# A change to a kernel

A Trainium2 kernel in raw Bass. Each change is traced through the code before it is run; then its result is given, and at the end why.

## The inputs

From the reference program:

~~~python
kernel_name = 'mk_decoder_preln_d2_seqx_r4_218c71'
~~~

The reference program's inputs, by name, type and shape:

~~~text
x: float32 [16, 256, 256]
ctx_1024: float32 [16, 256, 256]
fside_Bx1xSxS2_0: float32 [16, 1, 256, 256]
L0_attn_Wq: float32 [16, 256, 64]
L0_attn_Wk: float32 [16, 256, 64]
L0_attn_Wv: float32 [16, 256, 64]
L0_attn_Wo: float32 [16, 64, 256]
L0_attn_bq: float32 [16, 64]
L0_attn_bk: float32 [16, 64]
L0_attn_bv: float32 [16, 64]
L0_attn_bo: float32 [256]
L0_xattn_Wq: float32 [1024, 256]
L0_xattn_Wk: float32 [1024, 256]
L0_xattn_Wv: float32 [1024, 256]
L0_xattn_Wo: float32 [256, 1024]
L0_ffn_norm_weight: float32 [256]
L0_ffn_gate_w: float32 [8, 256]
L0_ffn_w1: float32 [8, 512, 256]
L0_ffn_b1: float32 [8, 512]
L0_ffn_w2: float32 [8, 256, 512]
L0_ffn_b2: float32 [8, 256]
L1_attn_w_qkv: float32 [768, 256]
L1_attn_w_out: float32 [256, 256]
L1_xattn_Wq: float32 [256, 256]
L1_xattn_bq: float32 [256]
L1_xattn_Wk: float32 [256, 256]
L1_xattn_bk: float32 [256]
L1_xattn_Wv: float32 [256, 256]
L1_xattn_bv: float32 [256]
L1_ffn_w_q: float32 [256, 512]
L1_ffn_w_k: float32 [256, 512]
L1_ffn_w_gate: float32 [256, 64]
L1_ffn_value_experts: float32 [8, 8, 256, 64]
L1_ffn_output_experts: float32 [8, 8, 64, 256]
~~~

## The kernel

This version passes the check below. Parts that the changes do not touch are left out, as marked.

~~~python
from contextlib import ExitStack
import concourse.bass as bass
from concourse import mybir
ALU = mybir.AluOpType
ACT = mybir.ActivationFunctionType
F32 = mybir.dt.float32
F32R = mybir.dt.float32r
U32 = mybir.dt.uint32
X = mybir.AxisListType.X
P = 128
D = 256
DC = D // P
S = 256
ST = S // P
B = 16
TILES = B * ST
X_PARTS = 8
MEASURED = TILES // X_PARTS
# ... lines 19 to 39 left out
    at = back % steps
# ... lines 41 to 43 left out
        if n < 0 or n >= B * steps:
            return None
        return n, at, b - over
    return b * steps + back, at, (b - over if over else b)
PIECE = 1024
# ... lines 49 to 67 stand in the diff
        self.load(eng, self.STAGES, len(self.list))
# ... lines 69 to 76 stand in the diff
            nc.vector.tensor_tensor(self.list[n][1], self.whole(n), self.list[n][0].bitcast(F32),
                                    ALU.subtract).then_inc(self.split, 1)
def product3(nc, out, stationary, moving, start, stop, **kw):
    (sh, sl), (mh, ml) = stationary, moving
# ... lines 81 to 86 left out
def constants(nc, c, pieces, load_first):
    with nc.semaphore("s_zero") as filled, nc.semaphore("s_const") as const_ready, \
            nc.semaphore("s_stats") as stats, nc.sbuf_tensor("bn_first", [P, MEASURED, 6], F32) as bn_all, \
            nc.sbuf_tensor("spare_first", [P, 1], F32) as spare, nc.Block() as block:
        c.spent += [filled, const_ready, stats]
        @block.gpsimd
        def _(pool):
# ... lines 94 to 100 left out
            nc.gpsimd.affine_select(out=c.ident[:], in_=c.ident[:], compare_op=ALU.not_equal, fill=1.0,
                                    base=0, pattern=[[-1, P]], channel_multiplier=1).then_inc(const_ready, 1)
            for mask, fill in ((c.causal, NEG_L0), (c.causal_min, NEG_MIN)):
                nc.gpsimd.affine_select(out=mask[:, P:], in_=mask[:, P:], compare_op=ALU.is_ge, fill=fill,
                                        base=0, pattern=[[-1, P]], channel_multiplier=1).then_inc(const_ready, 1)
            ready = 3
            for mask, width in ((c.half, 64), (c.head16, 16), (c.head16k, 16)):
                n = P // width
                nc.gpsimd.affine_select(out=mask[:], in_=mask[:], compare_op=ALU.is_ge, fill=0.0, base=0,
                                        pattern=[[-width, n]], channel_multiplier=1).then_inc(const_ready, 1)
                ready += 1
                pool.wait_ge(const_ready, ready)
                nc.gpsimd.affine_select(out=mask[:], in_=mask[:], compare_op=ALU.is_ge, fill=0.0, base=width - 1,
                                        pattern=[[width, n]], channel_multiplier=-1).then_inc(const_ready, 1)
# ... lines 115 to 128 left out
        def _(dve):
            nc.vector.memset(c.eps[:], LN_EPS).then_inc(c.begun, 1)
            for n in range(MEASURED):
                if n % (TILES // X_PARTS) == 0:
                    dve.wait_ge(c.x_in[n // (TILES // X_PARTS)], 16)
# ... lines 134 to 140 left out
def batch_stats(nc, dve, c, stats, b, bn=None, mv2=None):
# ... lines 142 to 147 left out
        last = nc.vector.bn_stats(bn[:, i, :], c.x[:, bass.ds(b * ST + i, 1), :].rearrange("p a d -> p (a d)"))
# ... lines 149 to 152 left out
        last = nc.vector.bn_aggr(mv2[:, i, :], bn[:, i, :])
    last.then_inc(stats, 1)
    dve.wait_ge(stats, 3 * b + 2)
    nc.vector.tensor_scalar(c.mv[:, bass.ds(b * ST, ST), :].rearrange("p a d -> p (a d)"),
                            mv2[:].rearrange("p a d -> p (a d)"), 1.0, None, ALU.mult).then_inc(stats, 1)
def attention(nc, c, tag, pieces, w, load_next, cross=False, causal=False, bias=None, bo=None):
# ... lines 159 to 163 left out
    with ExitStack() as ctx:
        sb = lambda name, shape, dt=F32: ctx.enter_context(nc.sbuf_tensor(f"{tag}_{name}", shape, dt))
        ps = lambda name: ctx.enter_context(nc.psum_tensor(f"{tag}_{name}", [P, 512], F32))
        def sem(name):
            c.spent.append(ctx.enter_context(nc.semaphore(f"{tag}_{name}")))
            return c.spent[-1]
# ... lines 170 to 230 left out
        def _(sp):
            def context(b):
# ... lines 233 to 235 left out
                sp.dma_start(ctx_stage[:], c.dram["ctxT"][:, bass.ds(b, 1), :, :].rearrange("p a c s -> p (a c) s")).then_inc(ctx_in, 16)
                sp.dma_start(mask_stage[:], c.dram["mask"][:, bass.ds(b, 1), :, :].rearrange("p a c s -> p (a c) s")).then_inc(mask_in, 16)
# ... lines 238 to 249 left out
        def _(pe):
# ... lines 251 to 260 left out
            def project(g, s, b):
# ... lines 262 to 265 left out
                if not late(b, 1):
                    pe.wait_ge(pieces.split, s + 1)
# ... lines 268 to 350 left out
        def _(dve):
# ... lines 352 to 397 left out
            def rest_k(g, s):
                dve.wait_ge(v_ready, g + 1)
                nc.vector.tensor_tensor(kT[1][:, s % 2, :], ps_kv[:, 0:S], kT[0][:, s % 2, :].bitcast(F32),
                                        ALU.subtract).then_inc(k_ready, 1)
            def row_max(g, s, j):
# ... lines 403 to 406 left out
                for i in range(ST):
                    n = (i + 1) * P if causal else S
                    add = c.causal[:, (ST - 1 - i) * P:(ST - 1 - i) * P + n] if causal else mask[:, i, :]
# ... lines 410 to 424 left out
            def rest_z(g, s):
# ... lines 426 to 428 left out
                if bias is not None:
                    nc.vector.scalar_tensor_tensor(zT[1][:, s % 2, :], z, bias["v"][:, s:s + 1], high,
                                                   ALU.add, ALU.subtract).then_inc(zT_ready, 1)
                else:
                    nc.vector.tensor_tensor(zT[1][:, s % 2, :], z, high, ALU.subtract).then_inc(zT_ready, 1)
            def rest_inputs(b):
                flat = lambda t: t[:].rearrange("p c s -> p (c s)")
                dve.wait_ge(xnT_round, b + 1)
                nc.vector.tensor_tensor(flat(xnT[1]), ps_q[:], flat(xnT[0]).bitcast(F32), ALU.subtract).then_inc(xnT_ready, 1)
                if isinstance(b, int) and b == 0 and not cross:
                    pieces.rest(nc, dve, 1, AHEAD)
                if cross:
                    dve.wait_ge(ctx_round, b + 1)
                    nc.vector.tensor_tensor(flat(ctxT[1]), flat(ctx_stage), flat(ctxT[0]).bitcast(F32),
                                            ALU.subtract).then_inc(ctx_ready, 1)
                    if isinstance(b, int) and b == 0:
                        pieces.rest(nc, dve, 1, AHEAD)
            def add_to_x(b):
                dve.wait_ge(projected, PAIRS * b + PAIRS)
                xb = c.x[:, bass.ds(b * ST, ST), :].rearrange("p a d -> p (a d)")
                nc.vector.tensor_tensor(xb, xb, ps_out[:], ALU.add).then_inc(out_read, 1)
            def add_bias(b):
                dve.wait_ge(out_read, b + 1)
                for i in range(ST):
                    xt = c.x[:, bass.ds(b * ST + i, 1), :].rearrange("p a d -> p (a d)")
# ... lines 454 to 503 left out
        def _(act):
            nc.scalar.activation(rstd[:, 0:known], c.mv[:, 0:known, 1:2].rearrange("p a d -> p (a d)"), ACT.Sqrt,
                                 bias=c.eps[:]).then_inc(rstd_s, 1)
            def take_rest():
                act.wait_ge(measured, TILES - MEASURED + 1)
# ... lines 509 to 589 left out
            steps(act, slot)
def routed_experts(nc, c, tag, pieces, w1, w2, gate_w, b1, b2, norm_w, load_next):
    E, HID, FC, TOPS = 8, 512, 4, 2
    NT = -(-(TOPS * TILES + E - 1) // 4) * 4
# ... lines 594 to 599 stand in the diff
        sem = lambda name: c.kept.enter_context(nc.semaphore(f"{tag}_{name}"))
        rstd = sb("rstd", [P, TILES])
        ms = sb("ms", [P, TILES])
        grow = sb("grow", [P, TILES])
        move = sb("move", [P, TILES])
# ... lines 605 to 614 stand in the diff
        top = sb("top", [P, TOPS, TILES], F32, choosing)
        pick = sb("pick", [P, TILES], F32, choosing)
        diff = sb("diff", [P, TILES], F32, choosing)
        ex = sb("ex", [P, TILES], F32, choosing)
        ones_f = eq[:, 0:P // E, :].rearrange("p n e -> p (n e)")
        tri_f = eq[:, P // E:2 * P // E, :].rearrange("p n e -> p (n e)")
# ... lines 621 to 634 stand in the diff
        choosing.close()
        working = ExitStack()
        rows = sb("rows", [P, RR, D], F32, working)
        xT = [sb(f"xT{n}", [P, 2, DC, P], F32R, working) for n in range(2)]
# ... lines 639 to 641 left out
        y = sb("y", [P, RY, D], F32, working)
        working.close()
        ps_x = [ps("ps_x0"), ps("ps_x1")]
        ps_h = [ps("ps_h0"), ps("ps_h1")]
# ... lines 646 to 654 stand in the diff
        tT_ready = sem("tT_ready")
        gated = sem("gated")
        lT_ready = sem("lT_ready")
        l_ps = sem("l_ps")
        made = sem("made")
        made_pool = sem("made_pool")
# ... lines 661 to 668 stand in the diff
        x_ready = sem("x_ready")
        h_ps = sem("h_ps")
        raw_ready = sem("raw_ready")
        ht_ps = sem("ht_ps")
        gelu_done = sem("gelu_done")
        h_round = sem("h_round")
        hT_ready = sem("hT_ready")
# ... lines 676 to 682 stand in the diff
        def all_stored(eng):
            for k in range(RY):
                eng.wait_ge(y_out[k], 16 * len(range(k, NT, RY)))
        def owners(eng):
            eng.wait_ge(made, CHOICES)
            regs = [eng.alloc_register(f"{tag}_owner{n}") for n in range(WORDS)]
            eng.load(regs, owner[0:1, :])
            words = [eng.snap(r, min_val=0, max_val=16 ** PER - 1) for r in regs]
            return regs, lambda n: ((words[n // PER] >> (4 * (n % PER))) & 7).with_bounds(min_val=0, max_val=E - 1)
# ... lines 692 to 724 stand in the diff
            nc.gpsimd.memset(run[1][:, 0:Q // 2, :], 0.0).then_inc(made_pool, 1)
# ... lines 726 to 748 stand in the diff
                nc.gpsimd.tensor_copy(hT[0][:, n % 2], h[:, n % 2]).then_inc(h_round, 1)
        @block.tensor
        def _(pe):
            c.wait_weights(pe, tag)
            def turn_t(b):
                pe.wait_ge(t_ready, b + 1)
# ... lines 755 to 761 left out
            def gates(b):
                pe.wait_ge(tT_ready, b + 1)
                if b == 0:
                    pe.wait_ge(pieces.split, 1)
# ... lines 766 to 782 left out
                if b >= 2:
                    turn_gates(b - 2)
            pe.wait_ge(const_round, 2)
# ... lines 786 to 791 stand in the diff
                pe.wait_ge(rows_in[n % RR], 16 * (n // RR + 1))
                if n >= 2:
                    pe.wait_ge(x_ready, n - 1)
                for dc in range(DC):
                    last = nc.tensor.transpose(ps_x[n % 2][:, dc * P:(dc + 1) * P], rows[:, n % RR, dc * P:(dc + 1) * P], c.ident[:])
                last.then_inc(xT_ps, 1)
            def first(n):
# ... lines 799 to 835 left out
        def _(dve):
# ... lines 837 to 839 left out
            nc.vector.tensor_tensor(ms[:], rstd[:], rstd[:], ALU.mult).then_inc(root, 1)
            dve.wait_ge(root, 4)
            nc.vector.tensor_tensor(ms[:], ms[:], c.mv[:, :, 1:2].rearrange("p a d -> p (a d)"), ALU.mult).then_inc(root, 1)
# ... lines 843 to 845 left out
            nc.vector.tensor_tensor(ms[:], ms[:], rstd[:], ALU.mult).then_inc(root, 1)
            dve.wait_ge(root, 8)
            def normal(n):
                return nc.vector.tensor_scalar(t[:, n % RT, :], xt(n), mean(n), ms[:, n:n + 1], ALU.subtract, ALU.mult)
# ... lines 850 to 855 stand in the diff
            def rest_tT(b):
                dve.wait_ge(tT_round, b + 1)
                for dc in range(DC):
                    last = nc.vector.scalar_tensor_tensor(tT[1][:, b % 2, dc, :], ps_x[b % 2][:, dc * S:(dc + 1) * S], norm_w[:, dc:dc + 1],
                                                          tT[0][:, b % 2, dc, :].bitcast(F32), ALU.mult, ALU.subtract)
# ... lines 861 to 870 left out
            def done(ins):
                nonlocal k
                k += 1
                ins.then_inc(made, 1)
# ... lines 875 to 887 stand in the diff
            best(0)
            done(nc.vector.scalar_tensor_tensor(logits[:], one[:, 0].bitcast(F32), NEG_MIN, logits[:], ALU.mult, ALU.add))
            best(1)
            done(nc.vector.tensor_tensor(diff[:], top[:, 1, :], top[:, 0, :], ALU.subtract))
            dve.wait_ge(counted, 2)
            span = lambda n, shift: flat(run[n][:, Q // 2 - shift:Q // 2 - shift + Q, :])
# ... lines 894 to 901 left out
            done(nc.vector.tensor_reduce(ends[0][:, 4:4 + E], full, X, ALU.add))
            done(nc.vector.tensor_scalar(first_row[:], ends[0][:, 4:4 + E], -1.0, None, ALU.mult))
            shift, side = 1, 0
            while shift < E:
                done(nc.vector.tensor_tensor(ends[1 - side][:, 4:4 + E], ends[side][:, 4:4 + E],
# ... lines 907 to 917 stand in the diff
            done(nc.vector.tensor_tensor(flat(at), span(src, 0), ps_tot[:], ALU.subtract))
            done(nc.vector.tensor_tensor(flat(at), flat(at), ps_pre[:], ALU.add))
# ... lines 920 to 925 stand in the diff
            done(nc.vector.reciprocal(wt[:, 0, :], wt[:, 0, :]))
            done(nc.vector.tensor_tensor(wt[:, 1, :], wt[:, 0, :], ex[:], ALU.mult))
# ... lines 928 to 940 stand in the diff
                for dc in range(DC):
                    last = nc.vector.scalar_tensor_tensor(xT[1][:, n % 2, dc, :], ps_x[n % 2][:, dc * P:(dc + 1) * P], norm_w[:, dc:dc + 1],
                                                          xT[0][:, n % 2, dc, :].bitcast(F32), ALU.mult, ALU.subtract)
# ... lines 944 to 949 left out
            def rest_h(n):
                dve.wait_ge(h_round, n + 1)
                nc.vector.tensor_tensor(hT[1][:, n % 2], h[:, n % 2], hT[0][:, n % 2].bitcast(F32), ALU.subtract).then_inc(hT_ready, 1)
            def take_y(n):
# ... lines 954 to 956 left out
                nc.vector.tensor_tensor(y[:, n % RY, :], ps_y[n % 2][:, 0:D],
                                        b2[:, bass.ds(owner_of(n) * D, D)], ALU.add).then_inc(y_ready, 1)
            rest_x(0)
            for n in range(NT + 3):
                if n >= 3:
                    take_y(n - 3)
                if 2 <= n < NT + 2:
                    rest_h(n - 2)
                if n + 1 < NT:
# ... lines 966 to 971 stand in the diff
        def _(act):
            nc.scalar.activation(rstd[:], c.mv[:, :, 1:2].rearrange("p a d -> p (a d)"), ACT.Sqrt, bias=c.eps[:]).then_inc(root, 1)
            act.wait_ge(root, 5)
# ... lines 975 to 982 left out
            for b in range(B):
                act.wait_ge(tT_ps, b + 1)
                if b >= 2:
                    act.wait_ge(gated, b - 1)
                for dc in range(DC):
                    last = nc.scalar.mul(tT[0][:, b % 2, dc, :], ps_x[b % 2][:, dc * S:(dc + 1) * S], norm_w[:, dc:dc + 1])
# ... lines 989 to 1001 stand in the diff
                if n >= 2:
                    act.wait_ge(h_ps, n - 1)
                for dc in range(DC):
# ... lines 1005 to 1023 left out
def small_heads(nc, c, tag, w_qk, w_v, load_next, softmax, bq=None, bk=None, bv=None, w_out=None):
    TOPS = 2
# ... lines 1026 to 1032 left out
    with ExitStack() as ctx:
        sb = lambda name, shape: ctx.enter_context(nc.sbuf_tensor(f"{tag}_{name}", shape, F32))
        ps = lambda name: ctx.enter_context(nc.psum_tensor(f"{tag}_{name}", [P, 512], F32))
        def sem(name):
            s = ctx.enter_context(nc.semaphore(f"{tag}_{name}"))
            if not softmax:
                c.spent_l1.append(s)
            return s
# ... lines 1041 to 1045 left out
        split = sb("split", [P, 2, S])
# ... lines 1047 to 1113 left out
        def _(sp):
            if not softmax:
                load_next(sp)
            else:
                def batch(b):
                    if late(b, 1):
                        sp.wait_ge(ctx_ready, b)
                    sp.dma_start(ctx_stage[:], c.dram["ctxT"][:, bass.ds(b, 1), :, :].rearrange("p a c s -> p (a c) s")).then_inc(ctx_in, 16)
                def store_x(b):
                    sp.wait_ge(added, STEPS * b + STEPS)
                    sp.dma_start(c.mid[bass.ds(b, 1)].rearrange("b p i d -> p (b i) d"),
                                 c.x[:, bass.ds(b * ST, ST), :]).then_inc(c.mid_out, 16)
# ... lines 1126 to 1134 left out
        if not softmax:
            @block.gpsimd
            def _(pool):
                def make_keep():
                    nc.gpsimd.memset(keep[:], 1.0).then_inc(keep_made, 1)
                    pool.wait_ge(keep_made, 1)
                    for blk in (0, 2):
                        nc.gpsimd.affine_select(out=keep[:, blk * P:(blk + 1) * P], in_=keep[:, blk * P:(blk + 1) * P],
                                                compare_op=ALU.is_ge, fill=0.0, base=0, pattern=[[1, P]],
                                                channel_multiplier=-1).then_inc(keep_made, 1)
# ... lines 1145 to 1152 left out
                def add_experts(b):
                    for i in range(ST):
                        n = b * ST + i
                        xt = c.x[:, n, :]
                        pool.wait_ge(gathered[i], 16 * TOPS * (b + 1))
                        for r in range(TOPS):
                            nc.gpsimd.tensor_scalar(fetched[:, i, r, :], fetched[:, i, r, :], c.wt[:, r, n:n + 1], None,
                                                    ALU.mult).then_inc(weighted, 1)
                        pool.wait_ge(weighted, TOPS * (n - ST) + 1)
                        nc.gpsimd.tensor_tensor(xt, xt, fetched[:, i, 0, :], ALU.add).then_inc(half_sum, 1)
                        pool.wait_ge(weighted, TOPS * (n - ST) + 2)
                        pool.wait_ge(half_sum, n + 1)
                        nc.gpsimd.tensor_tensor(xt, xt, fetched[:, i, 1, :], ALU.add).then_inc(summed, 1)
# ... lines 1166 to 1170 left out
        else:
            @block.gpsimd
            def _(pool):
# ... lines 1174 to 1181 left out
                def apart(g, s, b):
# ... lines 1183 to 1186 left out
                    nc.gpsimd.tensor_scalar(split[:, s % 2, :], qk[:, s // 2, 0, :], c.half16[:, s % 2:s % 2 + 1], None,
                                            ALU.mult).then_inc(split_ready, 1)
# ... lines 1189 to 1209 left out
        def _(pe):
# ... lines 1211 to 1241 left out
            def scores(g, s):
# ... lines 1243 to 1249 left out
                for i in range(ST):
                    for j in range(J):
                        rows = slice(32 * j, 32 * j + 32)
# ... lines 1253 to 1336 left out
        def _(dve):
# ... lines 1338 to 1346 left out
            def add_first():
                for i in range(ST):
                    xt = c.x[:, i, :]
# ... lines 1350 to 1578 left out
def gated_heads(nc, c, tag, pieces, w_qk, qk_halves, w_gate, w_val, w_out, load_own):
    STEPS, E, HEADS, LAST, OUT_LAG = 4, 8, 8, 5, 4
# ... lines 1581 to 1584 left out
    with ExitStack() as ctx:
        sb = lambda name, shape, dt=F32: ctx.enter_context(nc.sbuf_tensor(f"{tag}_{name}", shape, dt))
        ps = lambda name: ctx.enter_context(nc.psum_tensor(f"{tag}_{name}", [P, 512], F32))
        sem = lambda name: ctx.enter_context(nc.semaphore(f"{tag}_{name}"))
# ... lines 1589 to 1594 left out
        rev = sb("rev", [P, ST * HEADS, E])
        gate = sb("gate", [P, ST * HEADS, E])
        eq = sb("eq", [P, ST * HEADS, E])
# ... lines 1598 to 1631 left out
        made = sem("made")
# ... lines 1633 to 1694 left out
        def _(pool):
            pool.wait_ge(xn_ready, 1)
            nc.gpsimd.iota(rev[:], pattern=[[0, ST * HEADS], [-1, E]], base=E, channel_multiplier=0,
                           allow_small_or_imprecise_dtypes=True).then_inc(revved, 1)
# ... lines 1699 to 1701 left out
            nc.gpsimd.affine_select(out=sel, in_=sel, compare_op=ALU.not_equal, fill=1.0, base=0,
                                    pattern=[[-1, E], [-E, 2], [0, 64]], channel_multiplier=1).then_inc(made, 1)
# ... lines 1704 to 1708 left out
        def _(pe):
# ... lines 1710 to 1728 left out
            def project(g, s, b):
# ... lines 1730 to 1737 left out
                for w in range(2):
                    for dc in range(DC):
                        at, first, end = ps_qk[:, w * S:(w + 1) * S], dc == 0, dc == DC - 1
# ... lines 1741 to 1758 left out
            def scores(g, s, batches):
# ... lines 1760 to 1762 left out
                for i in range(ST):
                    for j in range(2):
                        rows = slice(64 * j, 64 * j + 64)
# ... lines 1766 to 1850 left out
        def _(dve):
# ... lines 1852 to 1867 left out
                def done(ins):
                    nonlocal k
                    k += 1
                    ins.then_inc(pick_s, 1)
                    dve.wait_ge(pick_s, PICKS * b + k)
# ... lines 1873 to 1914 left out
            def row_max(g, s, j):
# ... lines 1916 to 1919 left out
                for i in range(ST):
                    n = (i + 1) * P
                    add = c.causal_min[:, (ST - 1 - i) * P:(ST - 1 - i) * P + n]
# ... lines 1923 to 1953 left out
            def slot(b, s):
# ... lines 1955 to 1985 left out
                if not late(b, WHOLE) and b == WHOLE - 1 and s >= 2:
                    for n in range(2 * s - 4, 2 * s - 2):
                        dve.wait_ge(qk_round, n + 1)
                        nc.vector.tensor_tensor(qk_rest[:, n], w_qk[:, n], qk_rounded[:, n].bitcast(F32),
                                                ALU.subtract).then_inc(qk_split, 1)
# ... lines 1991 to 1994 left out
            dve.wait_ge(made, MADE)
# ... lines 1996 to 1998 left out
        def _(act):
# ... lines 2000 to 2045 left out
            def slot(b, s):
# ... lines 2047 to 2065 left out
                if not late(b, WHOLE) and b == WHOLE - 1 and s >= 2:
                    act.wait_ge(pieces.split, len(pieces.list))
# ... lines 2068 to 2072 left out
            act.wait_ge(made, MADE)
            run_steps(act, STEPS, slot, LAST)
def layouts(v):
# ... lines 2076 to 2083 left out
    def rows(w):
        return w.reshape(-1, P, w.shape[-1]).transpose(1, 0, 2)
    x = v["x"].reshape(TILES, P, D).transpose(1, 0, 2)
    ctx = v["ctx_1024"].reshape(B, S, DC, P).transpose(3, 0, 2, 1)
# ... lines 2088 to 2113 left out
def program(nc, dram, mid, slots, y, out):
    c = Core()
    c.mid = mid
    c.slots = slots
# ... lines 2118 to 2122 left out
    with ExitStack() as ctx:
        c.kept = ctx
        sb = lambda name, shape: ctx.enter_context(nc.sbuf_tensor(name, shape, F32))
        sem = lambda name: ctx.enter_context(nc.semaphore(name))
# ... lines 2127 to 2131 left out
        c.waited = sem("waited")
# ... lines 2133 to 2142 left out
        c.slot_at = ctx.enter_context(nc.sbuf_tensor("slot_at", [P, 2, TILES], U32))
        c.x_in = [sem(f"x_in{q}") for q in range(X_PARTS)]
        loads = {}
        def load(eng, tag, dst, src):
            eng.dma_start(dst, src).then_inc(loads[tag][0], 16)
            loads[tag][1] += 16
        for tag in ("a0", "c0", "f0", "l1", "c1", "f1"):
            loads[tag] = [sem(f"w_{tag}"), 0]
        c.wait_weights = lambda eng, tag: eng.wait_ge(loads[tag][0], loads[tag][1])
# ... lines 2152 to 2162 left out
        def halves(ctx, name, shape):
            rounded = ctx.enter_context(nc.sbuf_tensor(f"{name}_rounded", [P, *shape], F32R))
            arriving = ExitStack()
            whole = arriving.enter_context(nc.sbuf_tensor(f"{name}_whole", [P, *shape], F32))
            arriving.close()
            return [rounded, ctx.enter_context(nc.sbuf_tensor(f"{name}_rest", [P, *shape], F32R)), whole]
        staging = ExitStack()
        small = staging.enter_context(nc.sbuf_tensor("small", [P, Pieces.STAGES * PIECE], F32))
        staging.close()
        qk_rounded = ctx.enter_context(nc.sbuf_tensor("f1_qk_rounded", [P, 4, 2, DC, P], F32R))
# ... lines 2173 to 2179 stand in the diff
        pieces["c0"].list += [(None, None, None, dram["c0_w"][:, n]) for n in range(Pieces.STAGES)]
        def load_c0(sp):
            pieces["c0"].load(sp, 0, Pieces.STAGES)
        with ExitStack() as room:
            c.causal = room.enter_context(nc.sbuf_tensor("causal", [P, 2 * P], F32))
            w = halves(room, "a0_w", [8, 4 * D])
            attention_pieces("a0", w)
            a0, load_a0 = weights(room, "a0", bq=[8], bk=[8], bv=[8], bo=[D])
# ... lines 2188 to 2194 left out
        flat = lambda ap: ap.rearrange("p a b m -> p (a b m)") if len(ap.shape) == 4 else ap.rearrange("p a m -> p (a m)")
# ... lines 2196 to 2200 left out
        f0, load_f0_small = weights(room_f0, "f0", norm=[DC], b1=[32], b2=[8 * D])
# ... lines 2202 to 2235 left out
        whole = ExitStack()
# ... lines 2237 to 2247 left out
def kernel(**inputs):
# ... lines 2249 to 2251 left out
    nc = bacc.Bacc("TRN2", target_bir_lowering=False, num_devices=1)
    arrays, dram = {}, {}
    for name, a in layouts({k: np.asarray(v) for k, v in inputs.items()}).items():
        arrays[f"in_{name}"] = a
# ... lines 2256 to 2262 stand in the diff
    return r.results[0]["out_x"].transpose(1, 0, 2).reshape(B, S, D)
~~~

## The check

Each version is built for the chip and then run in the instruction-level simulator with its race detector on. The run must end, and the outputs must be finite and agree with the reference within bounds. A version can fail by a data race, a semaphore race, a deadlock, NaN or inf, wrong values, a read of memory that it has not written, or a refusal by the build. The simulator fills memory that was never written with NaN and refuses most reads of bytes that still belong to an earlier tile.

## Change 1, to the kernel above

~~~diff
--- before.py
+++ after.py
@@ -49,19 +49,25 @@
 class Pieces:
     STAGES = 2
     WINDOW = 4
-    def __init__(self, nc, ctx, tag, stage, list):
-        self.stage, self.list = stage, list
-        self.moved = [ctx.enter_context(nc.semaphore(f"{tag}_moved{n}")) for n in range(self.WINDOW)]
+    def __init__(self, nc, ctx, tag, stage, list, groups=None):
+        self.stage, self.list, self.groups = stage, list, groups
+        moved = len(groups) if groups else self.WINDOW
+        self.moved = [ctx.enter_context(nc.semaphore(f"{tag}_moved{n}")) for n in range(moved)]
         self.rounded = ctx.enter_context(nc.semaphore(f"{tag}_rounded"))
         self.split = ctx.enter_context(nc.semaphore(f"{tag}_split"))
     def whole(self, n):
         _, _, place, src = self.list[n]
         return self.stage[:, n, 0:src.shape[1]] if n < self.STAGES else place
+    def arrival(self, n):
+        if self.groups:
+            at = next(k for k, group in enumerate(self.groups) if n in group)
+            return self.moved[at], 16 * len(self.groups[at])
+        return self.moved[n % self.WINDOW], 16 * (n // self.WINDOW + 1)
     def load(self, eng, first, last):
         for n in range(first, min(last, len(self.list))):
-            if n >= self.WINDOW:
+            if n >= self.WINDOW and not self.groups:
                 eng.wait_ge(self.split, n - self.WINDOW + 1)
-            eng.dma_start(self.whole(n), self.list[n][3]).then_inc(self.moved[n % self.WINDOW], 16)
+            eng.dma_start(self.whole(n), self.list[n][3]).then_inc(self.arrival(n)[0], 16)
     def all_split(self, eng):
         eng.wait_ge(self.split, len(self.list))
     def load_rest(self, eng):
@@ -69,8 +75,13 @@
         self.all_split(eng)
     def round(self, nc, act, first, last):
         for n in range(first, min(last, len(self.list))):
-            act.wait_ge(self.moved[n % self.WINDOW], 16 * (n // self.WINDOW + 1))
+            act.wait_ge(*self.arrival(n))
             nc.scalar.copy(self.list[n][0], self.whole(n)).then_inc(self.rounded, 1)
+    def rest_by_pool(self, nc, pool, first, last):
+        for n in range(first, min(last, len(self.list))):
+            pool.wait_ge(self.rounded, n + 1)
+            nc.gpsimd.tensor_tensor(self.list[n][1], self.whole(n), self.list[n][0].bitcast(F32),
+                                    ALU.subtract).then_inc(self.split, 1)
     def rest(self, nc, dve, first, last):
         for n in range(first, min(last, len(self.list))):
             dve.wait_ge(self.rounded, n + 1)
@@ -594,6 +605,7 @@
     WORDS, PER = NT // 4, 4
     Q = TOPS * TILES
     RT, RR, RY = 4, 4, 3
+    GROUP = 8
     with ExitStack() as ctx:
         sb = lambda name, shape, dt=F32, room=ctx: room.enter_context(nc.sbuf_tensor(f"{tag}_{name}", shape, dt))
         ps = lambda name: ctx.enter_context(nc.psum_tensor(f"{tag}_{name}", [P, 512], F32))
@@ -605,10 +617,20 @@
         rms_eps = sb("rms_eps", [P, 1])
         wt, slot_at = c.wt, c.slot_at
         owner = sb("owner", [P, WORDS], U32)
+        ids = sb("ids", [P, NT], U32)
         choosing = ExitStack()
-        t = sb("t", [P, RT, D], F32, choosing)
-        tT = [sb(f"tT{n}", [P, 2, DC, S], F32R, choosing) for n in range(2)]
-        rev = sb("rev", [P, TILES, E], F32, choosing)
+        gating = ExitStack()
+        t = sb("t", [P, RT, D], F32, gating)
+        tT = [sb(f"tT{n}", [P, 2, DC, S], F32R, gating) for n in range(2)]
+        gating.close()
+        hot_row = sb("hot_row", [P, 2, GROUP, P], F32, choosing)
+        hot_tile = sb("hot_tile", [P, 2, GROUP, NT], F32, choosing)
+        rev = sb("rev", [P, E], F32, choosing)
+        row_no = sb("row_no", [P, P], F32, choosing)
+        block_no = sb("block_no", [P, NT], F32, choosing)
+        token_no = sb("token_no", [P, TILES], F32, choosing)
+        tile_of = sb("tile_of", [P, Q], F32, choosing)
+        row_of = sb("row_of", [P, Q], F32, choosing)
         logits = sb("logits", [P, TILES, E], F32, choosing)
         eq = sb("eq", [P, TILES, E], F32, choosing)
         one = sb("one", [P, TOPS, TILES, E], F32R, choosing)
@@ -621,14 +643,13 @@
         ones = sb("ones", [P, P], F32R, choosing)
         tri = sb("tri", [P, P], F32R, choosing)
         run = [sb(f"run{n}", [P, Q // 2 + Q, E], F32, choosing) for n in range(2)]
-        zeros = run[0][:, 0:Q // 2, :].rearrange("p n e -> p (n e)")
         step128 = sb("step128", [P, TILES], F32, choosing)
         full = logits[:].rearrange("p n e -> p (n e)").rearrange("p (e k) -> p e k", e=E)
         ends = [sb(f"ends{n}", [P, 4 + E], F32, choosing) for n in range(2)]
         first_row = sb("first_row", [P, E], F32, choosing)
         slot_f = sb("slot_f", [P, Q], F32, choosing)
-        tile_no = sb("tile_no", [P, NT, E - 1], F32, choosing)
-        owner_f = sb("owner_f", [P, NT], F32, choosing)
+        tile_no = hot_row[:, 1].rearrange("p g m -> p (g m)")[:, 0:NT * (E - 1)].rearrange("p (n e) -> p n e", e=E - 1)
+        owner_f = hot_tile[:, 1, 0, :]
         power = sb("power", [P, WORDS, PER], F32, choosing)
         word_f = sb("word_f", [P, WORDS], F32, choosing)
         lT = run[1][0:E, Q // 2:Q // 2 + 2 * S // E, :].rearrange("p n e -> p (n e)").rearrange("p (k s) -> p k s", k=2)
@@ -646,9 +667,13 @@
         ps_t = [ps("ps_t0"), ps("ps_t1")]
         ps_y = [ps("ps_y0"), ps("ps_y1")]
         ps_l, ps_pre, ps_tot = ps_y[0], ps_t[0], ps_t[1]
+        ps_ids = ps_y[1][:, 0:NT]
         root = sem("root")
         zeroed = sem("zeroed")
-        cleared = sem("cleared")
+        t_out = [sem(f"t_out{n}") for n in range(2)]
+        tile_hot = sem("tile_hot")
+        hot_ready = sem("hot_ready")
+        placed = sem("placed")
         t_ready = sem("t_ready")
         tT_ps = sem("tT_ps")
         tT_round = sem("tT_round")
@@ -661,8 +686,6 @@
         const_round = sem("const_round")
         ex_ready = sem("ex_ready")
         counted = sem("counted")
-        again = sem("again")
-        scattered = [sem(f"scattered{n}") for n in range(RT)]
         rows_in = [sem(f"rows_in{n}") for n in range(RR)]
         xT_ps = sem("xT_ps")
         x_round = sem("x_round")
@@ -676,7 +699,8 @@
         y_ps = sem("y_ps")
         y_ready = sem("y_ready")
         y_out = [sem(f"y_out{n}") for n in range(RY)]
-        CHOICES = 44
+        CHOICES = 49
+        SLOTS, PLACED = 37, 38
         xt = lambda n: c.x[:, n:n + 1, :].rearrange("p a d -> p (a d)")
         mean = lambda n: c.mv[:, n:n + 1, 0:1].rearrange("p a d -> p (a d)")
         flat = lambda ap: ap.rearrange("p a b -> p (a b)")
@@ -692,33 +716,35 @@
         block = ctx.enter_context(nc.Block())
         @block.sync
         def _(sp):
-            pieces.load_rest(sp)
+            def store_t(b):
+                sp.wait_ge(t_ready, b + 1)
+                sp.dma_start(c.slots[ST * b:ST * b + ST].rearrange("n p d -> p n d"),
+                             t[:, (ST * b) % RT:(ST * b) % RT + ST, :]).then_inc(t_out[b % 2], 16)
+            pieces.load(sp, Pieces.STAGES, 4)
+            for b in range(B):
+                store_t(b)
+                pieces.load(sp, 4 + b, 5 + b)
+            pieces.all_split(sp)
             load_next(sp)
-            for k in range(RT):
-                sp.wait_ge(scattered[k], 16 * TOPS * (TILES // RT))
-            sp.wait_ge(cleared, 16)
-            def load_rows(n):
-                if n >= RR:
-                    sp.wait_ge(xT_ps, n - RR + 1)
-                sp.dma_start(rows[:, n % RR, :], c.slots[n]).then_inc(rows_in[n % RR], 16)
             def store_y(n):
                 sp.wait_ge(y_ready, n + 1)
                 sp.dma_start(c.y[n], y[:, n % RY, :]).then_inc(y_out[n % RY], 16)
-            for n in range(NT + 8):
-                if n < NT:
-                    load_rows(n)
-                if n >= 8:
-                    store_y(n - 8)
+            for n in range(NT):
+                store_y(n)
             all_stored(sp)
         @block.gpsimd
         def _(pool):
             nc.gpsimd.memset(rms_eps[:], 1e-6).then_inc(root, 1)
-            nc.gpsimd.memset(zeros, 0.0).then_inc(zeroed, 1)
-            nc.gpsimd.iota(rev[:], pattern=[[0, TILES], [-1, E]], base=E, channel_multiplier=0,
+            nc.gpsimd.memset(run[0][:, 0:Q // 2, :], 0.0).then_inc(zeroed, 1)
+            nc.gpsimd.iota(rev[:], pattern=[[-1, E]], base=E, channel_multiplier=0,
+                           allow_small_or_imprecise_dtypes=True).then_inc(made_pool, 1)
+            nc.gpsimd.iota(row_no[:], pattern=[[1, P]], base=0, channel_multiplier=0,
+                           allow_small_or_imprecise_dtypes=True).then_inc(made_pool, 1)
+            nc.gpsimd.iota(block_no[:], pattern=[[1, NT]], base=0, channel_multiplier=0,
+                           allow_small_or_imprecise_dtypes=True).then_inc(made_pool, 1)
+            nc.gpsimd.iota(token_no[:], pattern=[[P, TILES]], base=0, channel_multiplier=1,
                            allow_small_or_imprecise_dtypes=True).then_inc(made_pool, 1)
             nc.gpsimd.iota(step128[:], pattern=[[P, TILES]], base=0, channel_multiplier=0,
-                           allow_small_or_imprecise_dtypes=True).then_inc(made_pool, 1)
-            nc.gpsimd.iota(tile_no[:], pattern=[[1, NT], [0, E - 1]], base=0, channel_multiplier=0,
                            allow_small_or_imprecise_dtypes=True).then_inc(made_pool, 1)
             for k in range(PER):
                 nc.gpsimd.memset(power[:, :, k:k + 1], float(16 ** k)).then_inc(made_pool, 1)
@@ -726,23 +752,27 @@
             for n in range(2):
                 nc.gpsimd.memset(ends[n][:, 0:4], 0.0).then_inc(made_pool, 1)
             nc.gpsimd.memset(ones_f, 1.0).then_inc(made_pool, 1)
-            pool.wait_ge(made_pool, 11)
+            pool.wait_ge(made_pool, 13)
             nc.gpsimd.affine_select(out=tri_f, in_=ones_f, compare_op=ALU.is_gt, fill=0.0, base=0,
                                     pattern=[[1, P]], channel_multiplier=-1).then_inc(made_pool, 1)
-            pool.wait_ge(zeroed, 1)
-            pool.dma_start(c.slots.rearrange("n p d -> p n d"),
-                           zeros.unsqueeze(1).broadcast_to([P, NT, D])).then_inc(cleared, 16)
             for spent in c.spent:
                 pool.sem_clear(spent)
-            pool.wait_ge(cleared, 16)
-            pool.wait_ge(made, CHOICES)
-            for n in range(TILES):
-                pool.wait_ge(again, n + 1)
-                for r in range(TOPS):
-                    pool.indirect_dma_start(c.slots.rearrange("n p d -> (n p) d"),
-                                            bass.IndirectOffsetOnAxis(ap=slot_at[:, r, n:n + 1], axis=0),
-                                            t[:, n % RT, :], None).then_inc(scattered[n % RT], 16)
+            pool.wait_ge(t_ready, B)
+            pool.wait_ge(pieces.split, 1)
+            pieces.rest_by_pool(nc, pool, 1, len(pieces.list))
+            def fetch_rows(n):
+                if n >= RR:
+                    pool.wait_ge(xT_ps, n - RR + 1)
+                pool.indirect_dma_start(rows[:, n % RR, :], None, c.slots.rearrange("n p d -> (n p) d"),
+                                        bass.IndirectOffsetOnAxis(ap=ids[:, n:n + 1], axis=0)).then_inc(rows_in[n % RR], 16)
+            for k in range(2):
+                pool.wait_ge(t_out[k], 16 * B // 2)
+            pool.wait_ge(made, PLACED)
+            for n in range(RR):
+                fetch_rows(n)
             for n in range(NT):
+                if n + RR < NT:
+                    fetch_rows(n + RR)
                 pool.wait_ge(gelu_done, n + 1)
                 if n >= 2:
                     pool.wait_ge(y_ps, n - 1)
@@ -786,6 +816,12 @@
             pe.wait_ge(made, 13)
             nc.tensor.matmul(ps_tot[:], ones[:], one[:].rearrange("p r n e -> p (r n e)"), start=True, stop=True).then_inc(counted, 1)
             nc.tensor.matmul(ps_pre[:], tri[:], one[:].rearrange("p r n e -> p (r n e)"), start=True, stop=True).then_inc(counted, 1)
+            for g in range(Q // GROUP):
+                pe.wait_ge(hot_ready, g + 1)
+                for i in range(GROUP):
+                    last = nc.tensor.matmul(ps_ids, hot_row[:, g % 2, i, :], hot_tile[:, g % 2, i, :],
+                                            start=(g == 0 and i == 0), stop=(g == Q // GROUP - 1 and i == GROUP - 1))
+                last.then_inc(placed, 1)
             regs, owner_of = owners(pe)
             pe.wait_ge(pieces.split, len(pieces.list))
             def turn_rows(n):
@@ -850,6 +886,7 @@
             def normalise(b):
                 if b >= 2:
                     dve.wait_ge(tT_ps, b - 1)
+                    dve.wait_ge(t_out[b % 2], 16 * (b // 2))
                 for i in range(ST):
                     last = normal(ST * b + i)
                 last.then_inc(t_ready, 1)
@@ -875,13 +912,13 @@
                 dve.wait_ge(made, k)
             wide = lambda ap: ap.unsqueeze(2).broadcast_to([P, TILES, E])
             dve.wait_ge(l_ps, B)
-            dve.wait_ge(made_pool, 12)
+            dve.wait_ge(made_pool, 14)
             dve.wait_ge(zeroed, 1)
             done(nc.vector.tensor_copy(flat(logits[:]), ps_l[:, 0:TILES * E]))
             def best(r):
                 done(nc.vector.tensor_reduce(top[:, r, :], logits[:], X, ALU.max))
                 done(nc.vector.tensor_tensor(eq[:], logits[:], wide(top[:, r, :]), ALU.is_equal))
-                done(nc.vector.tensor_tensor(eq[:], eq[:], rev[:], ALU.mult))
+                done(nc.vector.tensor_tensor(eq[:], eq[:], rev[:].unsqueeze(1).broadcast_to([P, TILES, E]), ALU.mult))
                 done(nc.vector.tensor_reduce(pick[:], eq[:], X, ALU.max))
                 done(nc.vector.tensor_tensor(one[:, r], eq[:], wide(pick[:]), ALU.is_equal))
             dve.wait_ge(const_round, 2)
@@ -907,11 +944,6 @@
                                              ends[side][:, 4 - shift:4 - shift + E], ALU.add))
                 shift, side = 2 * shift, 1 - side
             end = ends[side][:, 4:4 + E]
-            done(nc.vector.tensor_tensor(tile_no[:], tile_no[:], end[:, 0:E - 1].unsqueeze(1).broadcast_to([P, NT, E - 1]), ALU.is_ge))
-            done(nc.vector.tensor_reduce(owner_f[:], tile_no[:], X, ALU.add))
-            done(nc.vector.tensor_tensor(flat(power[:]), flat(power[:]), owner_f[:], ALU.mult))
-            done(nc.vector.tensor_reduce(word_f[:], power[:], X, ALU.add))
-            done(nc.vector.tensor_copy(owner[:], word_f[:]))
             done(nc.vector.tensor_tensor(first_row[:], first_row[:], end, ALU.add))
             done(nc.vector.tensor_scalar(first_row[:], first_row[:], float(P), None, ALU.mult))
             at = run[1 - src][:, Q // 2:Q // 2 + Q, :]
@@ -920,6 +952,35 @@
             done(nc.vector.tensor_tensor(at, at, first_row[:].unsqueeze(1).broadcast_to([P, Q, E]), ALU.add))
             done(nc.vector.tensor_tensor(at, at, one[:].rearrange("p r n e -> p (r n) e").bitcast(F32), ALU.mult))
             done(nc.vector.tensor_reduce(slot_f[:], at, X, ALU.add))
+            done(nc.vector.tensor_scalar(tile_of[:], slot_f[:], 1.0 / P, -(P - 1) / (2.0 * P), ALU.mult, ALU.add))
+            done(nc.vector.tensor_scalar(tile_of[:], tile_of[:], 1.5 * 2 ** 23, None, ALU.add))
+            done(nc.vector.tensor_scalar(tile_of[:], tile_of[:], -1.5 * 2 ** 23, None, ALU.add))
+            done(nc.vector.scalar_tensor_tensor(row_of[:], tile_of[:], -float(P), slot_f[:], ALU.mult, ALU.add))
+            assert k == SLOTS, k
+            for n in range(2):
+                dve.wait_ge(t_out[n], 16 * B // 2)
+            for g in range(Q // GROUP):
+                if g >= 2:
+                    dve.wait_ge(placed, g - 1)
+                each = lambda ap, n: ap.unsqueeze(2).broadcast_to([P, GROUP, n])
+                every = lambda ap, n: ap.unsqueeze(1).broadcast_to([P, GROUP, n])
+                at = slice(g * GROUP, (g + 1) * GROUP)
+                token = slice(g * GROUP % TILES, g * GROUP % TILES + GROUP)
+                nc.vector.tensor_tensor(hot_tile[:, g % 2], each(tile_of[:, at], NT), every(block_no[:], NT),
+                                        ALU.is_equal).then_inc(tile_hot, 1)
+                nc.vector.tensor_tensor(hot_row[:, g % 2], each(row_of[:, at], P), every(row_no[:], P), ALU.is_equal)
+                dve.wait_ge(tile_hot, g + 1)
+                nc.vector.tensor_tensor(hot_tile[:, g % 2], hot_tile[:, g % 2], each(token_no[:, token], NT),
+                                        ALU.mult).then_inc(hot_ready, 1)
+            dve.wait_ge(placed, Q // GROUP)
+            done(nc.vector.tensor_copy(ids[:], ps_ids))
+            assert k == PLACED, k
+            done(nc.vector.tensor_tensor(tile_no, block_no[:].unsqueeze(2).broadcast_to([P, NT, E - 1]),
+                                         end[:, 0:E - 1].unsqueeze(1).broadcast_to([P, NT, E - 1]), ALU.is_ge))
+            done(nc.vector.tensor_reduce(owner_f, tile_no, X, ALU.add))
+            done(nc.vector.tensor_tensor(flat(power[:]), flat(power[:]), owner_f, ALU.mult))
+            done(nc.vector.tensor_reduce(word_f[:], power[:], X, ALU.add))
+            done(nc.vector.tensor_copy(owner[:], word_f[:]))
             done(nc.vector.tensor_copy(slot_at[:].rearrange("p r n -> p (r n)"), slot_f[:]))
             dve.wait_ge(ex_ready, 1)
             done(nc.vector.tensor_scalar(wt[:, 0, :], ex[:], 1.0, None, ALU.add))
@@ -928,13 +989,6 @@
             done(nc.vector.tensor_scalar(grow[:], rstd[:], 1.0, None, ALU.add))
             done(nc.vector.tensor_tensor(move[:], c.mv[:, :, 0:1].rearrange("p a d -> p (a d)"), rstd[:], ALU.mult))
             assert k == CHOICES, k
-            for n in range(TILES):
-                if n >= RT:
-                    dve.wait_ge(scattered[n % RT], 16 * TOPS * (n // RT))
-                normal(n).then_inc(again, 1)
-                nc.vector.tensor_scalar(xt(n), xt(n), grow[:, n:n + 1], move[:, n:n + 1], ALU.mult, ALU.subtract)
-                if n % 2 == 0:
-                    pieces.rest(nc, dve, 1 + n // 2, 2 + n // 2)
             regs, owner_of = owners(dve)
             def rest_x(n):
                 dve.wait_ge(x_round, n + 1)
@@ -966,6 +1020,8 @@
                     rest_x(n + 1)
                 if n < NT:
                     take_raw(n)
+                if n < TILES:
+                    nc.vector.tensor_scalar(xt(n), xt(n), grow[:, n:n + 1], move[:, n:n + 1], ALU.mult, ALU.subtract)
             for r in regs:
                 dve.free_register(r)
         @block.scalar
@@ -989,13 +1045,15 @@
                 last.then_inc(tT_round, 1)
                 if b >= 1:
                     take_lT(b - 1)
+                if b % 2:
+                    pieces.round(nc, act, 1 + b // 2, 2 + b // 2)
             take_lT(B - 1)
-            act.wait_ge(made_pool, 12)
+            act.wait_ge(made_pool, 14)
             nc.scalar.copy(ones[:], ones_f).then_inc(const_round, 1)
             nc.scalar.copy(tri[:], tri_f).then_inc(const_round, 1)
             act.wait_ge(made, 13)
             nc.scalar.activation(ex[:], diff[:], ACT.Exp).then_inc(ex_ready, 1)
-            pieces.round(nc, act, 1, len(pieces.list))
+            pieces.round(nc, act, 1 + B // 2, len(pieces.list))
             regs, owner_of = owners(act)
             def round_x(n):
                 act.wait_ge(xT_ps, n + 1)
@@ -2173,7 +2231,8 @@
         room_x = ctx.enter_context(ExitStack())
         c.x = room_x.enter_context(nc.sbuf_tensor("x_sb", [P, TILES, D], F32))
         stage = small[:].rearrange("p (n m) -> p n m", n=Pieces.STAGES)
-        pieces = {tag: Pieces(nc, ctx, tag, stage, []) for tag in ("a0", "c0", "f0", "f1")}
+        pieces = {tag: Pieces(nc, ctx, tag, stage, []) for tag in ("a0", "c0", "f1")}
+        pieces["f0"] = Pieces(nc, ctx, "f0", stage, [], (range(1), range(1, 2), range(2, 5), range(5, 8), range(8, 12), range(12, 17)))
         def attention_pieces(tag, w):
             src = dram[f"{tag}_w"]
             pieces[tag].list += [(w[0][:, n], w[1][:, n], w[2][:, n], src[:, n]) for n in range(8)]
@@ -2256,7 +2315,7 @@
         dram[name] = nc.dram_tensor(f"in_{name}", a.shape, mybir.dt.from_np(a.dtype), kind="ExternalInput").ap()
     out = nc.dram_tensor("out_x", (P, TILES, D), F32, kind="ExternalOutput").ap()
     mid = nc.dram_tensor("x_mid", (B, P, ST, D), F32, kind="Internal").ap()
-    slots = nc.dram_tensor("f0_slot_rows", (72, P, D), F32, kind="Internal").ap()
+    slots = nc.dram_tensor("f0_token_rows", (TILES, P, D), F32, kind="Internal").ap()
     y = nc.dram_tensor("f0_slot_out", (72, P, D), F32, kind="Internal").ap()
     program(nc, dram, mid, slots, y, out)
     r = run_bass_kernel_spmd(nc, [arrays], core_ids=[0])
~~~

### Trace

1. Hunks in order.
 - `Pieces` gains `groups`, `arrival` and `rest_by_pool`. With groups, `load` drops its wait on `split`.
 - `routed_experts`: `GROUP = 8`; new `ids`, `hot_row`, `hot_tile`, `row_no`, `block_no`, `token_no`, `tile_of`, `row_of`. `t` and `tT` move into `gating`, which closes at once. `tile_no` and `owner_f` become views.
 - `ps_ids` is in `ps_y[1]`. Semaphores `t_out` (2), `tile_hot`, `hot_ready`, `placed` come in; `cleared`, `again`, `scattered` go. `CHOICES` becomes 49, with `SLOTS` 37 and `PLACED` 38.
 - SP stores `t` to DRAM. Pool gathers rows instead of scattering and does the weight rests. PE gets the one-hot matmuls. DVE gets slot arithmetic, and the `xt` update moves into the main loop. ACT rounds pieces 1 to 8 early. `f0` gets six groups; `slots` becomes (32, 128, 256).

2. Group arrivals. The ranges cover 0, 1, 2-4, 5-7, 8-11, 12-16: 17 pieces. The old DVE loop covered 1 to 16 (`1 + n // 2` up to n=30), which agrees. Piece 2 waits for 48 on its semaphore, the full sum of three DMAs, so no partial mixture of counts can meet it. Piece 12 waits for 80, five DMAs. The Trainium skill's DMA page warns that two DMAs sharing a semaphore can satisfy a partial wait; here every wait is for the total, `16 * len(self.groups[at])`.

3. Can the loads be late enough to lock ACT? SP loads 2 and 3, then piece 4+b after `store_t(b)`. ACT rounds piece 2 at b=3 and needs piece 4, loaded after `t_ready` 1. At b=9 it needs 5-7, loaded by SP b=3. At b=15 it rounds piece 8 and needs 8-11, loaded by SP b=7. The final `round(9..16)` needs piece 16, loaded at b=12. All lie behind ACT's own progress, so no cycle.

4. Dropped load window: each place belongs to one n. `halves` puts `whole` over `rest`, and only the rest of the same n writes there. Pool waits `self.rounded, n + 1`, after arrival and after ACT's read. Piece 1 is in stage slot 1; `all_split` still precedes `load_next`. Pool's first rest follows `pool.wait_ge(pieces.split, 1)`, so `split` increments from two engines are ordered. All operands are SBUF, legal for GpSimd. The DVE rest of piece 0 is in left-out lines.

5. `t` reuse. b=0 and b=1 write slots 0-1 and 2-3. b=2 waits `t_out[0]` at 16 (store 0) and `tT_ps` at 1. b=15 waits `t_out[1]` at 112, the seven stores b=1..13. `store_t(b)` waits `t_ready, b + 1`. Both sides of that DMA are [P, 2, 256], and tile n, partition p lands at row 128n+p, which is what `token_no` computes.

6. Aliasing, in bytes per partition from the base of `choosing`. `t` is 0-4096, `tT0` 4096-8192, `tT1` 8192-12288. `hot_row` is 0-8192; `hot_tile` is 2·8·72·4 = 4608, so 8192-12800. `rev` starts at 12800, beyond `gating`. Does Pool's early iota into `rev`, `row_no` or `token_no` hit live `tT`? No: 12288 is below 12800. The hot writes come after `l_ps` B, which ends the gate matmuls, and after both `t_out` at 128 (eight stores each).

7. Pool constants: five iotas, four `power` memsets, one `run[1]`, two `ends`, one `ones_f` make 13; `tri_f` makes 14. The waits 13, 14 and 14 match. `run[0][:, 0:Q // 2, :]` covers the old `zeros` bytes and still raises `zeroed`.

8. Choice counts. Before, `slot_f` was number 38 (44 less six after it). Removing five owner steps gives 33, four new give 37 = `SLOTS`. `ids` is 38. Five owner steps reach 43, `slot_at` 44, three for `wt` 47, `grow` and `move` 49. PE's `made` 13 is still `diff`: 1+5+1+5+1.

9. Slot arithmetic. For slot 128a+r, `tile_of` is a + r/128 − 127/256, a fraction from −0.496 to +0.496. It is exact in fp32, since slots are below 9216. Adding 1.5·2^23 rounds to the nearest integer, and subtracting returns a. `row_of` is r. Each `done` waits, so same-engine reads see fresh data.

10. One-hot loop. g=0: `hot_tile[:, 0]` [P,8,72] and `hot_row[:, 0]` [P,8,128]; `tile_hot` 1 is awaited before the multiply. `hot_row` has no increment of its own; does `hot_ready` cover it? The later multiply sits on the same strict FIFO queue, and its completion follows. g=2 waits `placed` 1, so group 0 is read out. g=7 waits `placed` 6, group 5 done. Token columns for g=4 are 32%32 = 0-8, correct for the second choice.

11. PE: out[row, tile] sums token numbers over partitions and 64 columns, stationary [128,128], moving [128,72], out [128,72] in one bank. `start` is true once, `stop` at the end. The `first_mm` clear touches only the `ps_y[1]` bank; `ps_l` is in `ps_y[0]`, counts in `ps_t`. The experts reach `ps_y[1]` only after `owners` at 49, past the `ids` copy. Each filled slot has one contributor, so 0-4095 are exact; empty slots get 0, a written DRAM row.

12. Pool's early fetch waits for `PLACED` rather than `CHOICES`. Does `rows` meet live choosing data? `rows` is 4·256·4 = 4096 at the base, the bytes of `hot_row[:, 0]`. DVE then writes `tile_no` at 4096-6112 and `owner_f` at 8192+2304. Disjoint. `xT` at 4096 is written only after `owners`. `placed` 8 was awaited by DVE before the 38th increment, so PE's reads of `hot_row` are over too.

13. Gather loop. n=0..3 fetched at once; trip 0 fetches 4 after `xT_ps` 1, trip 67 fetches 71 after `xT_ps` 68. `rows_in[n % 4]` counts match PE's `n // RR + 1`. Pool then waits `gelu_done` n+1, needing rows up to a few beyond n; n+4 is already requested. The DRAM source is complete through `t_out` 128 twice. `ids` is outside `choosing`, so it survives.

14. SP: `store_y(n)` for 0..71 needs only `y_ready`. `all_split` before it needs Pool's rests, which need ACT's rounding after `made` 13 and nothing from SP beyond loads already issued. No cycle.

15. The moved `xt` update runs once for n=0..31, after `grow` and `move` are done. `normalise` reads of `c.x` are earlier on the same engine and behind its `made` waits, and the second `normal` is gone.

16. Space and names: choosing shrinks from 15616 to 14272 bytes over the changed tensors, while `ids` adds 288. Semaphores: five new less six removed, plus two more for the `f0` groups, so one more net. The total cannot be formed from printed lines.

17. Weighing: no printed line gives a fault. The riskiest access is the gather into `rows` over `hot_row[:, 0]` while DVE still works in `choosing`; `pool.wait_ge(made, PLACED)`, behind `dve.wait_ge(placed, Q // GROUP)`, closes it. What remains is the unseen semaphore total and left-out lines. The forecast is a pass.

Verdict before the run: it passes the check (chance of passing: 82 in 100).

### Result

The version passed the check. It also gave the right result on a Trainium2 chip.

## Why change 1 passed

A near version failed with a data race:

~~~text
RaceCondition: Single-core race (core 0)
WRITE(f0_hot_row) without proper synchronization with prior op READ(f0_t) that updates f0_t_out0 to 128, but this WRITE only waited on f0_t_out0 >= 112. The prior op is SDMA packets on HWDGE queue of SP (qSPDynamicHW) engines 0,1,2,3,4,5,6,7,8,9,10,11,12,13,14,15 (#88 on engine 0).
Prior Instruction I-6481 :  SP DMACopy wait:S[f0_t_ready]>=15 out=[dt.float32@f0_slot_rows_set+917504:[[256, 128], [32768, 2], [1, 256]]] in=[dt.float32@f0_t_set:[[1024, 128], [256, 2], [1, 256]]] queue=qSPDynamicHW mode=Copy oob_is_err=True cce_op=AluOpType.bypass single_packet=False ant_dge_precooked=True  update:S[f0_t_out0]+=16
[cut]
~~~

From that version to this one (the hunks that bear on the fault; 5 others are left out):

~~~diff
--- before.py
+++ after.py
@@ -947,8 +954,10 @@
             done(nc.vector.tensor_reduce(slot_f[:], at, X, ALU.add))
             done(nc.vector.tensor_scalar(tile_of[:], slot_f[:], 1.0 / P, -(P - 1) / (2.0 * P), ALU.mult, ALU.add))
-            done(nc.vector.tensor_scalar(tile_of[:], tile_of[:], 2.0 ** 23, None, ALU.add))
-            done(nc.vector.tensor_scalar(tile_of[:], tile_of[:], -(2.0 ** 23), None, ALU.add))
+            done(nc.vector.tensor_scalar(tile_of[:], tile_of[:], 1.5 * 2 ** 23, None, ALU.add))
+            done(nc.vector.tensor_scalar(tile_of[:], tile_of[:], -1.5 * 2 ** 23, None, ALU.add))
             done(nc.vector.scalar_tensor_tensor(row_of[:], tile_of[:], -float(P), slot_f[:], ALU.mult, ALU.add))
             assert k == SLOTS, k
+            for n in range(2):
+                dve.wait_ge(t_out[n], 16 * B // 2)
             for g in range(Q // GROUP):
                 if g >= 2:
~~~

The change lays `hot_row` over the closed `gating` room. By the printed shapes, `t` takes 4096 bytes per partition at the base of that room, and `hot_row[:, 0]` takes the same 4096. SP's `store_t` still reads `t` by DMA when the gate work ends. `normalise` waits only `16 * (b // 2)`, which is 112 on `t_out[0]` at b=14. That covers the stores b=0 to 12 on that semaphore. The store of b=14 raises it to 128, and it reads slots 28 % 4 = 0 and 1, bytes 0 to 2048.

The line that keeps this right is `dve.wait_ge(t_out[n], 16 * B // 2)`, 128 for both n, before the first one-hot write.

The near version lacks that loop. Its message names the pair: a WRITE of `f0_hot_row` that "only waited on f0_t_out0 >= 112", against the SP DMA with `wait:S[f0_t_ready]>=15`, the store of b=14. The write is likely that of g=0. Waiting for `l_ps` orders PE's work, not a DMA's read of `t`. The rule comes from the message and from the skill's DMA page: only the full completion count of a DMA shows it finished.

The same hunk replaces 2^23 by 1.5·2^23. By the code, slot 0 gives −127/256, and below 2^23 the fp32 spacing is 0.5, so the old constant would return −0.5.

The trace in hindsight. The forecast was right. Step 6 decided it: it laid `hot_row` over `t` and `tT` in bytes and closed the overlap with both `t_out` at 128, eight stores each. Step 5 had the 112 that `normalise` leaves behind. Step 17 ranks the gather over `hot_row[:, 0]` as riskiest; the near version broke at the earlier DVE write over `t`, which step 6 had closed. The pass settles the doubts of step 16 about space and the semaphore total. Step 4 left the rest of piece 0 to left-out lines.

To carry over. When a new buffer is laid over one that a DMA still reads, check that its first writer waits for the full count including the last store; the waits of a rotating reuse loop stop one round short.
